# A change to a kernel

A Trainium2 kernel in raw Bass. Each change is traced through the code before it is run; then its result is given, and at the end why.

## The inputs

The reference program's inputs, by name, type and shape:

~~~text
x: float32 [1, 2048, 256]
ctx_2048: float32 [1, 1601, 512]
mask_S_fk1: float32 [2048]
mask_S_fk0: float32 [2048]
L0_xattn_Wq: float32 [256, 1024]
L0_xattn_Wk: float32 [512, 1024]
L0_xattn_Wv: float32 [512, 1024]
L0_xattn_Wo: float32 [1024, 256]
L0_xattn_bo: float32 [256]
L0_xattn_token_indices_A: int32 [2]
L0_xattn_token_indices_B: int32 [2]
L1_xattn_wq: float32 [256, 256]
L1_xattn_wk: float32 [512, 64]
L1_xattn_wv: float32 [512, 64]
L1_xattn_wo: float32 [256, 256]
L1_xattn_norm_w: float32 [256]
L2_xattn_Wq: float32 [256, 1024]
L2_xattn_Wk: float32 [512, 1024]
L2_xattn_Wv: float32 [512, 1024]
L2_xattn_Wo: float32 [1024, 256]
L2_xattn_bo: float32 [256]
L2_xattn_token_indices_A: int32 [2]
L2_xattn_token_indices_B: int32 [2]
L3_xattn_Wq: float32 [256, 1024]
L3_xattn_Wk: float32 [512, 1024]
L3_xattn_Wv: float32 [512, 1024]
L3_xattn_Wo: float32 [1024, 256]
L3_xattn_bo: float32 [256]
L3_xattn_token_indices_A: int32 [2]
L3_xattn_token_indices_B: int32 [2]
~~~

## The kernel

This version passes the check below. Parts that the changes do not touch are left out, as marked.

~~~python
from contextlib import ExitStack
import numpy as np
import concourse.bass as bass
from concourse import mybir
from concourse.alu_op_type import AluOpType as ALU
F32 = mybir.dt.float32
F32R = mybir.dt.float32r
I32 = mybir.dt.int32
ACT = mybir.ActivationFunctionType
AX = mybir.AxisListType
P128 = 128
BIG, HEADS, D = 3, 16, 64
GROUPS, D1 = 4, 16
ROUNDS = HEADS // GROUPS
NQ, NK, C, CC = 2048, 1601, 256, 512
PAIRS = HEADS // 2
QT, KT = NQ // P128, -(-NK // P128)
KREST = NK - (KT - 1) * P128
KP = NK + 1
KCH = [(0, 402), (402, 400), (802, 400), (1202, 400)]
JQ = NQ // 512
CT, CCT = C // P128, CC // P128
SUNITS = QT * len(KCH)
# ... lines 24 to 28 left out
MROW = 3 * QD + D1
NP = 7
HU = KT * JQ
# ... lines 32 to 38 stand in the diff
GSTEPS = range(0, KT - 2)
def rows_of(t):
    return KREST if t == KT - 1 else P128
def words(ap):
    return ap.bitcast(F32)
def part(n, j, parts=4):
    return range(n * j // parts, n * (j + 1) // parts)
# ... lines 46 to 52 left out
def s_tiles(h, g, u):
    if g >= ROW_STEP:
        v = u + (JQ * len(PV[ROW_STEP + 1]) if g > ROW_STEP else 0)
        return 2, (part(SUNITS, v, HU) if h + 2 < HEADS else range(0))
    v = JQ * sum(len(PV[i + 1]) for i in range(g)) + u
    if h + 1 >= HEADS:
# ... lines 59 to 66 stand in the diff
    return None
def takes_row(h, g, u):
    return g == ROW_STEP and u == 0 and h + 1 < HEADS
# ... lines 70 to 77 left out
def g_s_units(t):
# ... lines 79 to 81 left out
    return list(range(a * SUNITS // len(GSTEPS), (a + 1) * SUNITS // len(GSTEPS)))
def ring_order():
    out = []
    for l in range(BIG):
# ... lines 86 to 92 stand in the diff
                    if takes_row(h, g, u):
                        out.append(("m", first + h + 1, 0))
                    if o_item(h, g, u) is not None:
                        out.append(("o", l * PAIRS + (h - 3) // 2, o_item(h, g, u)))
                    ahead, tiles = s_tiles(h, g, u)
                    out += [("s", first + h + ahead, i) for i in tiles]
                if takes_sums(h, g):
                    out += [("z", first + h - 1, c) for c in range(2)]
        out += [("z", first + HEADS - 1, c) for c in range(2)]
# ... lines 102 to 105 left out
DVE_AT = {}
for _k in RING:
    if _k[0] != "z":
        DVE_AT[_k] = len(DVE_AT) + 1
# ... lines 110 to 112 left out
    for qd in range(QUADS):
# ... lines 114 to 118 left out
def attention_layers(nc, a):
    with ExitStack() as ctx:
        base = 16512
        def at(name, shape, offset, dt=F32):
            return nc.alloc_sbuf_tensor_at(name, shape, dt, offset=offset)
        def sem(name):
            return ctx.enter_context(nc.semaphore(name))
# ... lines 126 to 142 left out
        xacc = at("xacc", [128, CT, NQ], o)
# ... lines 144 to 147 left out
        QS = [at(f"QS{b}", [128, NQ], o + 8192 * b, F32R) for b in range(3)]
# ... lines 149 to 151 left out
        KS = [at(f"KS{b}", [128, KP], o + 6432 * b, F32R) for b in range(3)]
        o += 3 * 6432
        gwq = at("gwq", [128, CT, 128], o - 6432)
        gwo = at("gwo", [128, C], o - 6432 + 1024)
        KX = [at(f"KX{b}", [128, KP], o + 6432 * b, F32R) for b in range(2)]
        o += 2 * 6432
# ... lines 158 to 163 stand in the diff
        x_out = at("x_out", [128, QT, C], o)
        rawQ = at("rawQ", [128, NQ], o + 32768)
        o += 8192 * NP
        acc = [at(f"acc{b}", [128, JQ, 512], o + 8192 * b) for b in range(2)]
        wqh = at("wqh", [128, PAIRS, CT, 128], o, F32R)
# ... lines 169 to 177 stand in the diff
        Zs = at("Zs", [128, 2, 512], o + 4096)
        R = at("R", [128, 2, 512], o + 8192)
        o += 12288
        wo = [at(f"wo{b}", [128, C], o + 1024 * b) for b in range(2)]
        o += 2048
        o = main
        ch = at("ch", [128, CCT, KP], o, F32R)
# ... lines 185 to 200 stand in the diff
        bias_l = at("bias_l", [2, NQ], o + 16384, F32R)
        o += 26624
        wk_raw = [at(f"wk_raw{b}", [128, CCT, 128], o + 2048 * b) for b in range(2)]
# ... lines 204 to 218 stand in the diff
        GR = R[:, 0, :]
        dK = dram("k_parts", (BIG * PAIRS, 2, 2, D, KP))
        dKG = dram("gk_parts", (2, 128, KP))
        dV = dram("v_tiles", (BIG * PAIRS, 128, KT, 128))
        dWq = dram("wq_parts", (BIG, 2, 128, PAIRS, CT, 128))
        dQ = dram("q_parts", (BIG * PAIRS, 2, 128, NQ))
        dExt = dram("key_rows", (BIG, NROWS, KP))
        dBias = dram("bias_rows", (2, 2, NQ))
        def bank(name):
            return ctx.enter_context(nc.psum_tensor(name, [128, 512], F32))
        ST = [bank(f"ST{i}") for i in range(3)]
# ... lines 230 to 244 left out
        d_sv, d_bias, d_ext = sem("d_sv"), sem("d_bias"), sem("d_ext")
# ... lines 246 to 248 left out
        act_wv, dve_wv = sem("act_wv"), sem("dve_wv")
        act_wq, dve_wq = sem("act_wq"), sem("dve_wq")
        pe_k, act_k, dve_k = sem("pe_k"), sem("act_k"), sem("dve_k")
# ... lines 252 to 258 stand in the diff
        d_v = [sem(f"d_v{b}") for b in range(2)]
        d_q = [sem(f"d_q{i}") for i in range(NSTG)]
        act_xh, dve_xl = sem("act_xh"), sem("dve_xl")
        pe_q, act_qh, act_qw, pool_ql = sem("pe_q"), sem("act_qh"), sem("act_qw"), sem("pool_ql")
        pe_s, pe_m, pe_o, pe_z = sem("pe_s"), sem("pe_m"), sem("pe_o"), sem("pe_z")
        dve_ss, act_z = sem("dve_ss"), sem("act_z")
        dve_m = sem("dve_m")
        pe_st, act_p, pe_pv = sem("pe_st"), sem("act_p"), sem("pe_pv")
# ... lines 267 to 273 left out
        gpe_q, gact_q, gdve_q = sem("gpe_q"), sem("gact_q"), sem("gdve_q")
        gpe_o, gdve_x = sem("gpe_o"), sem("gdve_x")
        gd_q = sem("gd_q")
# ... lines 277 to 279 left out
        gpe_st, gact_p, gpe_pv = sem("gpe_st"), sem("gact_p"), sem("gpe_pv")
# ... lines 281 to 283 left out
        def wait(eng, s, value):
            if value > 0:
                eng.wait_ge(s, value)
# ... lines 287 to 302 left out
        def wait_ring(eng, at):
# ... lines 304 to 308 left out
            else:
                eng.wait_ge(dve_ss, DVE_AT[kind, n, i])
        def wait_added(eng, H, t):
            if t == 0:
                t = 1
            wait(eng, dve_a, added_by(dve_tiles, H, t))
            wait(eng, pool_a, added_by(pool_tiles, H, t))
        def added_by(tiles, H, t):
            mine = tiles(H % HEADS)
            return adds_before(tiles, H) + 2 * (mine.index(t) + 1) if t in mine else 0
# ... lines 319 to 325 stand in the diff
            for i in range(2):
                h = QT // 2 * 128
                sp.dma_start(x_land[i][:, :, :], a["x"][i * h:(i + 1) * h, :].rearrange("(t p) c -> p t c", p=128))\
# ... lines 329 to 334 left out
            for l in range(BIG):
                sp.dma_start(tok_i[:, l, :], a["tok"][l, :, :]).then_inc(d_tok, 16)
                sp.dma_start(bo[:, l, :], a["bo"][l, :, :]).then_inc(d_small, 16)
            sp.dma_start(nw[:, :], a["nw"][:, :]).then_inc(d_small, 16)
            def load_wk(m):
                src = (a["gwk"], a["gwv"])[m] if m < 2 else a["wk"][m - 2, :, :, :]
# ... lines 341 to 346 stand in the diff
                load_wk(m)
            for u in range(2):
                load_wv(u)
# ... lines 350 to 352 left out
            sp.dma_start(dBias[:, 0, :], words(bias_h[:, :])).then_inc(d_bias, 16)
            sp.dma_start(dBias[:, 1, :], words(bias_l[:, :])).then_inc(d_bias, 16)
# ... lines 355 to 365 left out
            def store_k(m):
                b, parts = m % 2, (skh, skl)
                for r in range(2):
# ... lines 369 to 372 left out
                    if m == 0:
                        sp.dma_start(dKG[r, :, :], words(parts[r][b][:, :])).then_inc(d_k[b], 16)
# ... lines 375 to 385 left out
            for qd in range(QUADS):
                if qd < BIG:
                    sp.wait_ge(dve_ext, qd + 1)
                    sp.dma_start(dExt[qd, 0:4, :], words(ext[1:NROWS, :])).then_inc(d_ext, 16)
                    sp.dma_start(dExt[qd, 4:5, :], words(ext[0:1, :])).then_inc(d_ext, 16)
                sp.wait_ge(act_v, KT * (qd + 1))
                for w in range(4):
                    sp.dma_start(dV[4 * qd + w, :, :, :], sv[:, w, :, :]).then_inc(d_sv, 16)
                for i in range(4):
                    store_k(2 + 4 * qd + i)
                    next_wk(2 + 4 * qd + i)
                    u, n = 4 * qd + 4 + i, 4 * qd + i
                    if u + 2 < BIG * PAIRS:
                        sp.wait_ge(dve_wv, u + 1)
                        load_wv(u + 2)
                    sp.wait_ge(dve_wq, n + 1)
                    sp.dma_start(dWq[n // PAIRS, 0, :, n % PAIRS, :, :], words(wqs_h[n % 2][:, :, :])).then_inc(d_wqo[n % 2], 16)
# ... lines 403 to 408 stand in the diff
            sp.wait_ge(d_ext, 32 * BIG)
# ... lines 410 to 428 stand in the diff
            def load_head_qx(H):
                e = H % 2 * D
                for r in range(2):
                    sp.dma_start(words(QX[H % 2][r * D:r * D + D, :]), dQ[H // 2, r, e:e + D, :]).then_inc(d_x[H % 2], 16)
            def load_v(n):
                sp.dma_start(Vp[n % 2][:, :, :], dV[n, :, :, :]).then_inc(d_v[n % 2], 16)
            def load_wo(n):
                sp.dma_start(wo[n % 2][:, :], a["wo"][n, :, :]).then_inc(d_wo[n % 2], 16)
            def max_row(H):
# ... lines 438 to 466 stand in the diff
                            load_head_q(H)
                            load_head_qx(H)
# ... lines 469 to 492 stand in the diff
                for i, r in enumerate(order):
                    rows = QD if i < 3 else D1
                    src = (hi, lo)[r]
                    sp.dma_start(words(to[i * QD:i * QD + rows, :]), src[0:rows, :]).then_inc(done, 16)
            def group_q(h):
# ... lines 498 to 500 left out
                elif h >= 2:
                    sp.wait_ge(gpe_st, (h - 1) * GUNITS)
                q = slice(g * QD, g * QD + QD)
                stack(GQ[h % 2], words(Q4hi[q, :]), words(Q4lo[q, :]), (0, 1, 0, 1), gd_q)
            def group_max(h):
                sp.wait_ge(gdve_mrow, h + 1)
                sp.dma_start(words(GQ[h % 2][MROW:MROW + 1, :]).rearrange("o (t p) -> o t p", p=128),
                             words(mrow[:, :])).then_inc(gd_m, 16)
            def group_layer():
                sp.wait_ge(pe_st, HU * HEADS)
# ... lines 511 to 513 left out
                for g in range(GROUPS):
                    k = slice(g * QD, g * QD + QD)
                    stack(KG[g], dKG[0, k, :], dKG[1, k, :], (0, 0, 1, 1), gd_k)
                for h in range(HEADS):
                    group_q(h)
                    if h % GROUPS == 0 and h + GROUPS < HEADS:
                        sp.dma_start(gwq[:, :, :], a["gwq"][h // GROUPS + 1, :, :, :]).then_inc(gd_wq, 16)
                    group_max(h)
# ... lines 522 to 528 stand in the diff
                    head(l, h)
                if l == 0:
                    group_layer()
            for t in range(0, QT, 4):
# ... lines 533 to 535 left out
            sp.wait_ge(d_out, 16 * QT // 4)
        @block.gpsimd
        def _(gp):
            gp.memset(ident[:, :], 0.0).then_inc(pool_set, 1)
            gp.wait_ge(pool_set, 1)
            gp.affine_select(out=ident[:, :], in_=ident[:, :], compare_op=ALU.not_equal, fill=1.0, base=0,
                             pattern=[[-1, 128]], channel_multiplier=1).then_inc(pool_set, 1)
            gp.memset(ones[:, :], 1.0).then_inc(pool_set, 1)
            gp.iota(row_no[:, 0:1], [[0, 1]], base=0, channel_multiplier=1).then_inc(pool_set, 1)
            gp.wait_ge(pool_set, 4)
            gp.wait_ge(d_bias, 32)
            gp.memset(sv[64:128, :, KT - 1, :], 0.0).then_inc(pool_sv, 1)
            gp.wait_ge(pool_sv, 1)
            gp.wait_ge(act_g, 4)
            gp.memset(Vg[:, :, :].rearrange("p t (g d) -> p (t g) d", g=GROUPS)[:, :, D1:QD], 1.0).then_inc(pool_vg, 1)
            def divide(H, j):
                c, r, e = j // 2, slice(64 * (j % 2), 64 * (j % 2) + 64), H % 2
                gp.wait_ge(dve_r, 2 * H + c + 1)
                gp.wait_ge(act_o, 2 * H + c + 1)
                wait(gp, pe_o, 8 * (H // 2))
                wait(gp, pool_on, 4 * H + j)
                gp.tensor_tensor(On[64 * e:64 * e + 64, j * 512:(j + 1) * 512], Oraw[r, c, :], R[r, c, :], ALU.mult)\
                    .then_inc(pool_on, 1)
            def head(H):
                first = adds_before(pool_tiles, H)
                for t in range(3, KT):
                    k = rows_of(t)
                    if H % HEADS > 0 and t in (7, 8, 9, 10):
                        if H % HEADS + 1 < HEADS:
                            gp.wait_ge(pool_a, first + 2 * (t - 3))
                        divide(H - 1, t - 7)
                        gp.wait_ge(pool_on, 4 * H - 3 + t - 7)
                    if t not in pool_tiles(H % HEADS):
                        continue
                    for c in range(2):
                        q = slice(2 * c, 2 * c + 2)
                        out = acc[H % 2][0:k, q, :]
                        gp.wait_ge(act_p, HU * H + JQ * t + 2 * c + 2)
                        if t == 3:
                            gp.wait_ge(dve_a, added_by(dve_tiles, H, 2) - 1 + c)
                        else:
                            gp.wait_ge(pool_a, first + 2 * (t - 4) + c + 1)
                        gp.tensor_tensor(out, out, P[0:k, slot(H, t), q, :], ALU.add).then_inc(pool_a, 1)
            def group_divide(h):
                g = h % GROUPS
                gp.wait_ge(gdve_r, h + 1)
                if g == 0 and h > 0:
                    gp.wait_ge(gpe_o, 8 * (h // GROUPS))
                for j in range(JQ):
                    q = slice(j * QD, j * QD + QD)
                    gp.tensor_tensor(On[g * QD:g * QD + QD, j * 512:(j + 1) * 512], Oraw[q, h % 2, :], GR[q, :],
                                     ALU.mult).then_inc(gpool_on, 1)
            def group_layer():
                gp.wait_ge(pe_st, HU * HEADS)
                gp.wait_ge(pool_on, 4 * HEADS)
                for k in KG:
                    gp.memset(words(k[3 * QD:4 * QD, :]), 1.0).then_inc(pool_ones, 1)
                for h in range(HEADS):
# ... lines 594 to 601 stand in the diff
                for j in range(JQ):
                    divide(l * HEADS + HEADS - 1, j)
# ... lines 604 to 606 left out
        def _(pe):
# ... lines 608 to 647 left out
            for qd in range(QUADS):
                pe.wait_ge(dve_wv, 4 * qd + 4)
# ... lines 650 to 660 left out
            def s_tile(H, i):
                at = RING_AT["s", H, i]
                if i == 0:
                    pe.wait_ge(d_s[H % 3], 64 * (H // 3 + 1))
# ... lines 665 to 668 left out
            def transpose_max(H):
                at = RING_AT["m", H, 0]
                pe.wait_ge(dve_m, H + 1)
                wait_ring(pe, at)
                pe.transpose(SS[at % 3][0:QT, 0:128], negm[:, :], ident[:, :]).then_inc(pe_m, 1)
            def scores(H, t, j):
                n, k = HU * H + JQ * t + j, rows_of(t)
# ... lines 676 to 681 stand in the diff
                pe.matmul(bank, KS[H % 3][0:MXROW + 1, t * 128:t * 128 + k], QS[H % 3][0:MXROW + 1, q],
                          start=False, stop=True).then_inc(pe_st, 1)
            def values(H, t):
                k, e, n = rows_of(t), H % 2, H // 2
                if t == 0:
                    pe.wait_ge(d_v[n % 2], 16 * (n // 2 + 1))
                    wait(pe, act_o, 2 * H)
# ... lines 689 to 692 left out
                last.then_inc(pe_pv, 1)
            def sums(H):
                wait_added(pe, H, KT - 1)
                for c in range(2):
# ... lines 697 to 701 left out
                    last.then_inc(pe_z, 1)
            def output(n, i):
# ... lines 704 to 709 left out
                pe.matmul(SS[at % 3][:, :], wo[n % 2][:, ct * 128:(ct + 1) * 128], On[:, j * 512:(j + 1) * 512],
                          start=True, stop=True).then_inc(pe_o, 1)
            def q_phase(l):
                H0 = l * HEADS
                wait(pe, act_p, HU * H0)
                pe.wait_ge(d_wq, 32 * (l + 1))
                for q in range(QITEMS):
                    n, p, j = QITEMS * l + q, q // JQ, slice(q % JQ * 512, q % JQ * 512 + 512)
                    if p == 0:
                        pe.wait_ge(dve_xl, JQ * l + q + 1)
                    if q >= 3:
                        pe.wait_ge(act_qw, n - 2)
                    bank = ST[q % 3][:, :]
                    for ct in range(CT):
                        pe.matmul(bank, wqh[:, p, ct, :], xh[:, ct, j], start=ct == 0, stop=False)
                        pe.matmul(bank, wqh[:, p, ct, :], xl[:, ct, j], start=False, stop=False)
                        last = pe.matmul(bank, wql[:, p, ct, :], xh[:, ct, j], start=False, stop=ct == CT - 1)
# ... lines 727 to 734 stand in the diff
            def head(l, h):
                H = l * HEADS + h
                for g in range(STEPS):
                    for u, (on, t, j) in enumerate(units(h, g)):
# ... lines 739 to 746 left out
                    pe.wait_ge(act_p, HU * H + JQ * (PV[g][-1] + 1))
# ... lines 748 to 751 left out
            def end(l):
# ... lines 753 to 755 left out
            def group_project(rnd):
                pe.wait_ge(gd_wq, 16 * (rnd + 1))
                for j in range(JQ):
# ... lines 759 to 761 left out
                    last.then_inc(gpe_q, 1)
            def group_s(h, i):
                if i == 0:
                    pe.wait_ge(gd_q, 64 * (h + 1))
                    wait(pe, gdve_mrow, h)
                if i >= len(GS):
                    pe.wait_ge(gdve_s, h * SUNITS + i - len(GS) + 1)
                else:
                    wait(pe, gdve_s, h * SUNITS)
# ... lines 771 to 773 left out
                pe.matmul(GS[i % len(GS)][:, 0:w], GQ[h % 2][0:MROW, qt * 128:(qt + 1) * 128],
                          KG[h % GROUPS][0:MROW, o:o + w], start=True, stop=True).then_inc(gpe_s, 1)
            def group_transpose_max(h):
                pe.wait_ge(gdve_m, h + 1)
                pe.transpose(SS[0][0:QT, 0:128], negm[:, :], ident[:, :]).then_inc(gpe_m, 1)
            def group_sums(h):
                pe.wait_ge(gact_o, h + 1)
                wait(pe, gact_z, h)
                pe.matmul(GZB[:, :], sel[:, :], Oraw[:, h % 2, :], start=True, stop=True).then_inc(gpe_z, 1)
            def group_attend(h, bank_free=lambda j: None):
                g, other = h % GROUPS, h + 1 < HEADS
                def scores(t, j):
                    k = rows_of(t)
                    if t > 0:
                        pe.wait_ge(gact_p, h * GUNITS + JQ * (t - 1) + j + 1)
                    pe.matmul(GST[j][0:k, :], KG[g][0:MROW + 1, t * 128:t * 128 + k],
                              GQ[h % 2][0:MROW + 1, j * 512:(j + 1) * 512], start=True, stop=True).then_inc(gpe_st, 1)
# ... lines 791 to 816 left out
            def group_output(rnd):
                pe.wait_ge(gd_wo, 16 * (rnd + 1))
                for i in range(CT * JQ):
                    ct, j = i % CT, i // CT
                    if ct == 0:
                        pe.wait_ge(gpool_on, 4 * GROUPS * rnd + 4 * (GROUPS - 1) + j + 1)
                    if i >= 4:
                        pe.wait_ge(gdve_x, 8 * rnd + i - 3)
                    pe.matmul(GST[i % 4][:, :], gwo[:, ct * 128:(ct + 1) * 128], On[:, j * 512:(j + 1) * 512],
                              start=True, stop=True).then_inc(gpe_o, 1)
                pe.wait_ge(gdve_x, 8 * rnd + 8)
            def all_p(h):
                pe.wait_ge(gact_p, (h + 1) * GUNITS)
            def group_layer():
                pe.wait_ge(dve_ss, DVE_AT["o", PAIRS - 1, 7])
# ... lines 832 to 845 left out
                for h in range(HEADS):
                    if h % GROUPS == 3 and h + 1 < HEADS:
                        all_p(h - 1)
                        rnd = h // GROUPS + 1
                        group_project(rnd)
                        group_attend(h, lambda j: pe.wait_ge(gdve_q, 4 * rnd + j + 1))
# ... lines 852 to 865 left out
            pe.wait_ge(dve_ss, DVE_AT["o", BIG * PAIRS - 1, 7])
            for t in range(QT):
                if t >= 3:
                    pe.wait_ge(dve_out, t - 2)
                for ct in range(CT):
                    last = pe.transpose(ST[t % 3][:, ct * 128:(ct + 1) * 128], xacc[:, ct, t * 128:(t + 1) * 128],
                                        ident[:, :])
                last.then_inc(pe_out, 1)
        @block.scalar
# ... lines 875 to 880 stand in the diff
                     PB[BEFORE_AT["x", i, 0] % 8][:, :].rearrange("p (t c q) -> p c t q", t=2, c=2)).then_inc(act_set, 1)
            for t in range(KT):
                bank, k = PB[BEFORE_AT["c", t, 0] % 8][:, :].rearrange("p (c k) -> p c k", c=CCT), rows_of(t)
                act.wait_ge(pe_set, QT // 2 + t + 1)
                copy(ch[:, :, t * 128:t * 128 + k], bank[:, :, 0:k]).then_inc(act_set, 1)
            copy(ch[:, :, NK:KP], bank[:, :, KREST - 1:KREST]).then_inc(act_set, 1)
            def split_wk(m):
                act.wait_ge(d_wk[m % 2], 16 * (m // 2 + 1))
                wait(act, pe_k, 4 * (m - 1))
                copy(wkh[m % 2][:, :, :], wk_raw[m % 2][:, :, :]).then_inc(act_wk, 1)
            def split_wv(u):
                act.wait_ge(d_wv[u % 2], 16 * (u // 2 + 1))
                wait(act, pe_v, KT * (u // 4))
                copy(wvh[:, :, u % 4, :], wv_raw[u % 2][:, :, :]).then_inc(act_wv, 1)
            def split_wq(n):
                act.wait_ge(d_wqr[n % 2], 16 * (n // 2 + 1))
                wait(act, d_wqo[n % 2], 32 * (n // 2))
                copy(wqs_h[n % 2][:, :, :], wq_raw[n % 2][:, :, :]).then_inc(act_wq, 1)
            def take_k(m):
                for c, (o, w) in enumerate(KCH):
                    act.wait_ge(pe_k, 4 * m + c + 1)
                    bank = PB[BEFORE_AT["k", m, c] % 8]
                    if m == 1:
                        copy(vt[:, o:o + w], bank[:, 0:w]).then_inc(act_k, 1)
                    else:
                        if c == 0 and m >= 2:
                            wait(act, d_k[m % 2], k_stored(m - 2))
                        copy(skh[m % 2][:, o:o + w], bank[:, 0:w]).then_inc(act_k, 1)
# ... lines 909 to 923 left out
            for qd in range(QUADS):
                wait(act, d_sv, 64 * qd)
                for t in range(KT):
                    k = rows_of(t)
                    act.wait_ge(pe_v, KT * qd + t + 1)
                    copy(sv[0:k, :, t, :], PB[BEFORE_AT["v", qd, t] % 8][0:k, :].rearrange("k (w d) -> k w d", w=4))\
                        .then_inc(act_v, 1)
                for i in range(4):
                    m, u, n = 2 + 4 * qd + i, 4 * qd + 4 + i, 4 * qd + i
                    take_k(m)
                    if m + 2 < NW:
                        split_wk(m + 2)
# ... lines 936 to 942 stand in the diff
                    act.wait_ge(pe_pv, at - NP + 1)
# ... lines 944 to 949 stand in the diff
                    act.activation(P[0:k, slot(H, t), j, :], ST[n % 3][0:k, :], ACT.Exp, scale=SCALE).then_inc(act_p, 1)
            def take_o(H):
                act.wait_ge(pe_pv, KT * (H + 1))
                for c in range(2):
                    if H % HEADS > 0:
                        act.wait_ge(pool_on, 4 * H - 2 + 2 * c)
                    copy(Oraw[:, c, :], OAB[c][:, :]).then_inc(act_o, 1)
            def take_z(H):
                for c in range(2):
                    act.wait_ge(pe_z, 2 * H + c + 1)
# ... lines 960 to 981 stand in the diff
                H = l * HEADS + h
                for g in range(STEPS):
                    if takes_sums(h, g - 1):
                        take_z(H - 1)
                    for on, t, j in units(h, g):
# ... lines 987 to 994 stand in the diff
                    act.wait_ge(gpe_q, 4 * rnd + j + 1)
                    if rnd > 0 and j == 0:
                        act.wait_ge(gd_q, GROUPS * 64 * rnd)
                    copy(Q4hi[:, j * 512:(j + 1) * 512], GST[j][:, :]).then_inc(gact_q, 1)
            def group_take_z(h):
                act.wait_ge(gpe_z, h + 1)
                wait(act, gdve_r, h)
                copy(Z, GZB[:, :]).then_inc(gact_z, 1)
            def group_attend(h):
                for t in range(KT):
                    k = rows_of(t)
                    for j in range(JQ):
                        u = JQ * t + j
                        act.wait_ge(gpe_st, h * GUNITS + u + 1)
# ... lines 1009 to 1017 left out
                copy(Oraw[:, h % 2, :], GOB[:, :]).then_inc(gact_o, 1)
                group_take_z(h)
            def group_layer():
                act.wait_ge(dve_ss, DVE_AT["o", PAIRS - 1, 7])
# ... lines 1022 to 1043 left out
        def _(dve):
# ... lines 1045 to 1052 left out
            for t in range(KT):
                bank, k = PB[BEFORE_AT["c", t, 0] % 8][:, :].rearrange("p (c k) -> p c k", c=CCT), rows_of(t)
                dve.wait_ge(act_set, QT // 2 + t + 1 + (t == KT - 1))
                q = slice(t * 128, t * 128 + k)
                dve.tensor_tensor(cl[:, :, q], bank[:, :, 0:k], ch[:, :, q], ALU.subtract).then_inc(dve_cl, 1)
# ... lines 1058 to 1077 left out
            def key_rows(l):
                if l == 0:
                    dve.wait_ge(pool_set, 4)
                    dve.wait_ge(d_tok, 16 * BIG)
# ... lines 1082 to 1104 left out
                wait(dve, d_ext, 32 * l)
# ... lines 1106 to 1108 left out
            for u in range(2):
                split_wv(u)
            take_k(0)
# ... lines 1112 to 1117 stand in the diff
                for i in range(4):
                    m, u, n = 2 + 4 * qd + i, 4 * qd + 4 + i, 4 * qd + i
                    take_k(m)
                    if m + 2 < NW:
                        split_wk(m + 2)
# ... lines 1123 to 1128 stand in the diff
                dve.tensor_reduce(mpart[H % 2][:, i // len(KCH), c:c + 1], SS[RING_AT["s", H, i] % 3][:, 0:w],
                                  AX.X, ALU.max).then_inc(dve_ss, 1)
            def head_max(H):
                dve.wait_ge(dve_ss, DVE_AT["s", H, SUNITS - 1])
                wait(dve, pe_m, H)
                dve.tensor_reduce(negm[:, :], mpart[H % 2][:, :, :], AX.X, ALU.max, negate=True).then_inc(dve_m, 1)
            def max_row(H):
                dve.wait_ge(pe_m, H + 1)
                wait(dve, d_m, 16 * H)
                dve.tensor_copy(mrow[:, :], SS[RING_AT["m", H, 0] % 3][0:QT, 0:128]).then_inc(dve_ss, 1)
            def add(H, t):
                k = rows_of(t)
                for c in range(2):
                    q = slice(2 * c, 2 * c + 2)
                    out = acc[H % 2][0:k, q, :]
                    dve.wait_ge(act_p, HU * H + JQ * t + 2 * c + 2)
                    if t == 1:
                        wait(dve, pe_z, 2 * (H - 1))
# ... lines 1147 to 1150 left out
            def reciprocals(H, c):
                dve.wait_ge(act_z, 2 * H + c + 1)
                wait(dve, pool_on, 4 * H)
                dve.reciprocal(R[:, c, :], Zs[:, c, :]).then_inc(dve_r, 1)
            def add_output(n, i):
                dve.wait_ge(pe_o, 8 * n + i + 1)
                x, bank = xacc[:, i % CT, i // CT * 512:i // CT * 512 + 512], SS[RING_AT["o", n, i] % 3]
                if n % PAIRS == 0:
                    dve.wait_ge(d_small, 16 * (BIG + 1))
                    dve.scalar_tensor_tensor(x, bank[:, :], bo[:, n // PAIRS, i % CT:i % CT + 1], x, ALU.add, ALU.add)\
                        .then_inc(dve_ss, 1)
                else:
# ... lines 1163 to 1177 stand in the diff
                    for u in range(len(units(h, g))):
                        if takes_row(h, g, u):
                            max_row(H + 1)
                        if o_item(h, g, u) is not None:
                            add_output(l * PAIRS + (h - 3) // 2, o_item(h, g, u))
# ... lines 1183 to 1196 left out
            def end(l):
                H, n = l * HEADS + HEADS - 1, l * PAIRS + PAIRS - 1
                for c in range(2):
# ... lines 1200 to 1205 stand in the diff
                    dve.wait_ge(gact_q, 4 * rnd + j + 1)
                    dve.tensor_tensor(Q4lo[:, q], GST[j][:, :], Q4hi[:, q], ALU.subtract).then_inc(gdve_q, 1)
            def group_s_max(h, i):
                w = KCH[i % len(KCH)][1]
                if i == 0:
                    wait(dve, gdve_m, h)
                dve.wait_ge(gpe_s, h * SUNITS + i + 1)
                dve.tensor_reduce(mpart[0][:, i // len(KCH), i % len(KCH):i % len(KCH) + 1], GS[i % len(GS)][:, 0:w],
                                  AX.X, ALU.max).then_inc(gdve_s, 1)
            def group_max(h):
                dve.wait_ge(gdve_s, (h + 1) * SUNITS)
                dve.tensor_reduce(negm[:, :], mpart[0][:, :, :], AX.X, ALU.max, negate=True).then_inc(gdve_m, 1)
                dve.wait_ge(gpe_m, h + 1)
                wait(dve, gd_m, 16 * h)
                dve.tensor_copy(mrow[:, :], SS[0][0:QT, 0:128]).then_inc(gdve_mrow, 1)
            def group_reciprocals(h):
                dve.wait_ge(gact_z, h + 1)
                wait(dve, gpool_on, 4 * h)
# ... lines 1224 to 1231 left out
            def group_add(rnd):
                for i in range(CT * JQ):
                    ct, j = i % CT, i // CT
# ... lines 1235 to 1240 stand in the diff
                                      None, ALU.mult).then_inc(dve_sel, 1)
                for j in range(JQ):
                    dve.wait_ge(pe_sq, j + 1)
                    dve.tensor_scalar(rawQ[:, j * 512:(j + 1) * 512], GB[j][:, :], 1.0 / C, EPS, ALU.mult, ALU.add)\
                        .then_inc(dve_var, 1)
                for j in range(JQ):
                    q = slice(j * 512, (j + 1) * 512)
# ... lines 1248 to 1273 left out
            for t in range(QT):
                dve.wait_ge(pe_out, t + 1)
                dve.tensor_copy(x_out[:, t, :], ST[t % 3][:, 0:C]).then_inc(dve_out, 1)
# ... lines 1277 to 1331 left out
~~~

## The check

Each version is built for the chip and then run in the instruction-level simulator with its race detector on. The run must end, and the outputs must be finite and agree with the reference within bounds. A version can fail by a data race, a semaphore race, a deadlock, NaN or inf, wrong values, a read of memory that it has not written, or a refusal by the build. The simulator fills memory that was never written with NaN and refuses most reads of bytes that still belong to an earlier tile.

## Change 1, to the kernel above

~~~diff
--- before.py
+++ after.py
@@ -32,7 +32,9 @@
 QITEMS = PAIRS * JQ
 SROWS = D + 4
 MXROW = SROWS
-NSTG = 5
+NSTG = 11
+S_FROM, S_TO = 10, 26
+ROW_ITEM = S_TO + 1
 QUADS = BIG * PAIRS // 4
 NW = BIG * PAIRS + 2
 GUNITS = KT * JQ
@@ -59,8 +61,7 @@
         return 1, range(0)
     return 1, (part(SUNITS, v, BEFORE_ROW) if h == 0 else part(SUNITS, HU - BEFORE_ROW + v, HU))
 def q_tiles(q):
-    first = 10
-    return part(SUNITS, q - first, QITEMS - first) if q >= first else range(0)
+    return part(SUNITS, q - S_FROM, S_TO - S_FROM) if S_FROM <= q < S_TO else range(0)
 def o_item(h, g, u):
     if h % 2 == 1 and h >= 3 and g < 2 and u % 2 == 0:
         return 4 * g + u // 2
@@ -86,7 +87,8 @@
         first = l * HEADS
         for q in range(QITEMS):
             out += [("s", first, i) for i in q_tiles(q)]
-        out.append(("m", first, 0))
+            if q == ROW_ITEM:
+                out.append(("m", first, 0))
         for h in range(HEADS):
             for g in range(STEPS):
                 for u in range(len(units(h, g))):
@@ -158,6 +160,7 @@
         Vp = [at(f"Vp{b}", [128, KT, 128], o + 6656 * b) for b in range(2)]
         o += 2 * 6656
         P = at("P", [128, NP, JQ, 512], o)
+        staging = [o + 32768 + 4096 * i for i in range(NSTG - 5)]
         xh = at("xh", [128, CT, NQ], o, F32R)
         xl = at("xl", [128, CT, NQ], o + 16384, F32R)
         PG = [at(f"PG{i}", [128, 512], o + 2048 * i) for i in range(16)]
@@ -169,9 +172,9 @@
         wql = at("wql", [128, PAIRS, CT, 128], o + 8192, F32R)
         xq = at("xq", [128, CT, NQ], o)
         o += 16384
-        sth = [at(f"sth{i}", [128, 512], o + 4096 * i, F32R) for i in range(NSTG)]
-        stl = [at(f"stl{i}", [128, 512], o + 4096 * i + 2048, F32R) for i in range(NSTG)]
-        stw = [at(f"stw{i}", [128, 512], o + 4096 * i + 2048) for i in range(NSTG)]
+        staging = [o + 4096 * i for i in range(5)] + staging
+        stq = [at(f"stq{i}", [128, 2, 512], b, F32R) for i, b in enumerate(staging)]
+        stw = [at(f"stw{i}", [128, 512], b) for i, b in enumerate(staging)]
         On = at("On", [128, NQ], o)
         o += 8192
         Oraw = at("Oraw", [128, 2, 512], o)
@@ -185,16 +188,24 @@
         o += 25632
         cl = at("cl", [128, CCT, KP], o, F32R)
         o += 25632
+        skh = [at(f"skh{b}", [128, KP], o + 12864 * b, F32R) for b in range(2)]
+        skl = [at(f"skl{b}", [128, KP], o + 12864 * b + 6432, F32R) for b in range(2)]
+        o += 2 * 12864
+        wq_raw = [at(f"wq_raw{b}", [128, CT, 128], o + 1024 * b) for b in range(2)]
+        wqs_h = [at(f"wqs_h{b}", [128, CT, 128], o + 2048 + 1024 * b, F32R) for b in range(2)]
+        wqs_l = [at(f"wqs_l{b}", [128, CT, 128], o + 4096 + 1024 * b, F32R) for b in range(2)]
+        o += 6144
+        x_land = [at(f"x_land{i}", [128, QT // 2, C], o + 8192 * i) for i in range(2)]
+        vt = at("vt", [128, KP], o)
+        o += 16384
         c_land = at("c_land", [128, KT, CC], o)
         key, hit, hit2 = (at(n, [NROWS, KP], o + 6432 * i) for i, n in enumerate(("key", "hit", "hit2")))
         ext = at("ext", [NROWS, KP], o + 3 * 6432, F32R)
         o += 26624
-        x_land = [at(f"x_land{i}", [128, QT // 2, C], o + 8192 * i) for i in range(2)]
-        vt = at("vt", [128, KP], o)
-        o += 16384
-        skh = [at(f"skh{b}", [128, KP], o + 12864 * b, F32R) for b in range(2)]
-        skl = [at(f"skl{b}", [128, KP], o + 12864 * b + 6432, F32R) for b in range(2)]
-        o += 2 * 12864
+        wv_raw = [at(f"wv_raw{b}", [128, CCT, 128], o + 2048 * b) for b in range(2)]
+        wvh = at("wvh", [128, CCT, 4, 128], o + 4096, F32R)
+        wvl = at("wvl", [128, CCT, 4, 128], o + 4096 + 8192, F32R)
+        o += 4096 + 16384
         sv = at("sv", [128, 4, KT, 128], o)
         msk = at("msk", [2, NQ], o)
         bias_h = at("bias_h", [2, NQ], o + 8192, F32R)
@@ -204,15 +215,7 @@
         wkh = [at(f"wkh{b}", [128, CCT, 128], o + 4096 + 2048 * b, F32R) for b in range(2)]
         wkl = [at(f"wkl{b}", [128, CCT, 128], o + 8192 + 2048 * b, F32R) for b in range(2)]
         o += 12288
-        wv_raw = [at(f"wv_raw{b}", [128, CCT, 128], o + 2048 * b) for b in range(2)]
-        wvh = at("wvh", [128, CCT, 4, 128], o + 4096, F32R)
-        wvl = at("wvl", [128, CCT, 4, 128], o + 4096 + 8192, F32R)
-        o += 4096 + 16384
-        wq_raw = [at(f"wq_raw{b}", [128, CT, 128], o + 1024 * b) for b in range(2)]
-        wqs_h = [at(f"wqs_h{b}", [128, CT, 128], o + 2048 + 1024 * b, F32R) for b in range(2)]
-        wqs_l = [at(f"wqs_l{b}", [128, CT, 128], o + 4096 + 1024 * b, F32R) for b in range(2)]
-        o += 6144
-        KG = [KX[0], KX[1], KS[0], KS[1]]
+        KG = [KS[1], KX[0], KS[0], KX[1]]
         GQ = [QX[0], QX[1]]
         Q4hi, Q4lo = QS[0], QS[1]
         Z = Zs[:, 0, :]
@@ -252,7 +255,6 @@
         pe_g, act_g = sem("pe_g"), sem("act_g")
         pe_v, act_v = sem("pe_v"), sem("act_v")
         dve_bias, dve_tok, dve_ext = sem("dve_bias"), sem("dve_tok"), sem("dve_ext")
-        sp_go = sem("sp_go")
         d_wq, d_wo, d_m = sem("d_wq"), [sem(f"d_wo{b}") for b in range(2)], sem("d_m")
         d_s = [sem(f"d_s{b}") for b in range(3)]
         d_x = [sem(f"d_x{b}") for b in range(2)]
@@ -319,7 +321,9 @@
         def k_stored(m):
             return 32 + 64 * (m // 2) if m % 2 == 0 else 64 * (m // 2)
         def slot(H, t):
-            return (KT * H + t) % NP
+            return (KT * (H % HEADS) + t) % NP
+        def q_stored(l, q):
+            return 16 * (l * len(range(q % NSTG, QITEMS, NSTG)) + q // NSTG + 1)
         block = ctx.enter_context(nc.Block())
         @block.sync
         def _(sp):
@@ -341,6 +345,8 @@
                 sp.dma_start(wk_raw[m % 2][:, :, :], src[:, :, :]).then_inc(d_wk[m % 2], 16)
             def load_wv(u):
                 sp.dma_start(wv_raw[u % 2][:, :, :], a["wv"][u, :, :, :]).then_inc(d_wv[u % 2], 16)
+            def load_wq(l, r):
+                sp.dma_start(words((wqh, wql)[r][:, :, :, :]), dWq[l, r, :, :, :, :]).then_inc(d_wq, 16)
             def load_wq_raw(n):
                 sp.dma_start(wq_raw[n % 2][:, :, :], a["wq"][n, :, :, :]).then_inc(d_wqr[n % 2], 16)
             for m in range(2):
@@ -403,6 +409,10 @@
                     sp.dma_start(dWq[n // PAIRS, 1, :, n % PAIRS, :, :], words(wqs_l[n % 2][:, :, :])).then_inc(d_wqo[n % 2], 16)
                     if n + 2 < BIG * PAIRS:
                         load_wq_raw(n + 2)
+                    if n == BIG * PAIRS - 2:
+                        sp.wait_ge(d_sv, 64 * QUADS)
+                        load_wq(0, 0)
+                        load_wq(0, 1)
             sp.wait_ge(d_k[0], k_stored(NW - 2))
             sp.wait_ge(d_k[1], k_stored(NW - 1))
             sp.wait_ge(d_sv, 64 * QUADS)
@@ -410,19 +420,18 @@
             sp.wait_ge(act_g, 4)
             for b in range(2):
                 sp.wait_ge(d_wqo[b], 32 * (BIG * PAIRS // 2))
-            sp.sem_inc(sp_go, 1)
             def load_head_k(H):
                 b, n = H % 3, H // 2
                 sp.dma_start(words(KS[b][0:D, :]), dK[n, H % 2, 0, :, :]).then_inc(d_s[b], 16)
                 sp.dma_start(words(KS[b][D:D + NROWS, :]), dExt[H // HEADS, :, :]).then_inc(d_s[b], 16)
-                sp.dma_start(words(QS[b][D:SROWS, :]), dBias.rearrange("m r q -> (m r) q")).then_inc(d_s[b], 16)
+            def load_head_b(H):
+                sp.dma_start(words(QS[H % 3][D:SROWS, :]), dBias.rearrange("m r q -> (m r) q")).then_inc(d_s[H % 3], 16)
             def load_head_kx(H):
                 sp.dma_start(words(KX[H % 2][:, :]), dK[H // 2, H % 2, :, :, :].rearrange("r d k -> (r d) k"))\
                     .then_inc(d_x[H % 2], 16)
             def wait_q(H):
-                for i in range(JQ):
-                    n = JQ * (H // 2) + i
-                    sp.wait_ge(d_q[n % NSTG], 32 * (n // NSTG + 1))
+                for q in range(JQ * (H // 2 % PAIRS), JQ * (H // 2 % PAIRS) + JQ):
+                    sp.wait_ge(d_q[q % NSTG], q_stored(H // HEADS, q))
             def load_head_q(H):
                 e = H % 2 * D
                 sp.dma_start(words(QS[H % 3][0:D, :]), dQ[H // 2, 1, e:e + D, :]).then_inc(d_s[H % 3], 16)
@@ -438,29 +447,25 @@
                 sp.wait_ge(dve_ss, DVE_AT["m", H, 0])
                 sp.dma_start(words(QS[H % 3][MXROW:MXROW + 1, :]).rearrange("o (t p) -> o t p", p=128),
                              words(mrow[:, :])).then_inc(d_m, 16)
+            def first_loads():
+                for H in range(3):
+                    load_head_k(H)
+                    load_head_b(H)
+                for H in range(2):
+                    load_head_kx(H)
+                for n in range(2):
+                    load_v(n)
+                    load_wo(n)
             def q_phase(l):
                 H0, n0 = l * HEADS, l * PAIRS
-                wait(sp, pe_z, 2 * H0)
-                for r, to in ((0, wqh), (1, wql)):
-                    sp.dma_start(words(to[:, :, :, :]), dWq[l, r, :, :, :, :]).then_inc(d_wq, 16)
-                wait(sp, pe_st, HU * H0)
-                for H in range(H0, H0 + 3):
-                    load_head_k(H)
-                for H in range(H0, H0 + 2):
-                    load_head_kx(H)
-                wait(sp, pe_pv, KT * H0)
-                for n in range(n0, n0 + 2):
-                    load_v(n)
-                wait(sp, pe_o, 8 * n0)
-                for n in range(n0, n0 + 2):
-                    load_wo(n)
+                if l == 2:
+                    sp.wait_ge(pe_z, 2 * H0)
+                    load_wq(l, 1)
                 for q in range(QITEMS):
                     n = QITEMS * l + q
-                    p, j, i = n0 + q // JQ, slice(q % JQ * 512, q % JQ * 512 + 512), n % NSTG
-                    sp.wait_ge(act_qh, n + 1)
-                    sp.dma_start(dQ[p, 1, :, j], words(sth[i][:, :])).then_inc(d_q[i], 16)
                     sp.wait_ge(pool_ql, n + 1)
-                    sp.dma_start(dQ[p, 0, :, j], words(stl[i][:, :])).then_inc(d_q[i], 16)
+                    sp.dma_start(dQ[n0 + q // JQ, :, :, q % JQ * 512:q % JQ * 512 + 512].rearrange("r d q -> d r q"),
+                                 words(stq[q % NSTG][:, :, :])).then_inc(d_q[q % NSTG], 16)
                     if q == 6:
                         wait_q(H0)
                         for H in range(H0, H0 + 2):
@@ -469,24 +474,34 @@
                     if q == 12:
                         wait_q(H0 + 2)
                         load_head_q(H0 + 2)
-                max_row(H0)
+                    if q == ROW_ITEM:
+                        max_row(H0)
+                if l == 2:
+                    sp.wait_ge(pe_o, 8 * n0)
+                    load_wo(n0 + 1)
             def head(l, h):
-                H = l * HEADS + h
+                H, end = l * HEADS + h, (BIG if l > 0 else 1) * HEADS
                 if h + 1 < HEADS:
                     max_row(H + 1)
+                elif H + 1 < end:
+                    sp.wait_ge(pe_z, 2 * H)
+                    load_wq(l + 1, 0)
                 sp.wait_ge(pe_st, HU * (H + 1))
+                if H + 3 < end:
+                    load_head_k(H + 3)
+                    load_head_b(H + 3)
                 if h + 3 < HEADS:
-                    load_head_k(H + 3)
                     wait_q(H + 3)
                     load_head_q(H + 3)
+                if H + 2 < end:
+                    load_head_kx(H + 2)
                 if h + 2 < HEADS:
-                    load_head_kx(H + 2)
                     wait_q(H + 2)
                     load_head_qx(H + 2)
-                if h % 2 == 1 and h + 4 < HEADS:
+                if h % 2 == 1 and H + 4 < end:
                     sp.wait_ge(pe_pv, KT * (H + 1))
                     load_v(H // 2 + 2)
-                if h % 2 == 1 and h >= 3 and h + 2 < HEADS:
+                if h % 2 == 1 and h >= 3 and H + 2 < end:
                     sp.wait_ge(pe_o, 8 * (H // 2))
                     load_wo(H // 2 + 1)
             def stack(to, hi, lo, order, done):
@@ -522,7 +537,27 @@
                     if h % GROUPS == 1 and h > GROUPS:
                         sp.wait_ge(gpe_o, 8 * (h // GROUPS))
                         sp.dma_start(gwo[:, :], a["gwo"][h // GROUPS, :, :]).then_inc(gd_wo, 16)
-                sp.wait_ge(gdve_x, 8 * ROUNDS)
+                    if h == HEADS - 3:
+                        sp.wait_ge(gpe_q, 4 * ROUNDS)
+                        for r in range(2):
+                            load_wq(1, r)
+                        for n in range(PAIRS, PAIRS + 2):
+                            load_v(n)
+                            load_wo(n)
+                    if h == HEADS - 2:
+                        load_head_k(HEADS)
+                    if h == HEADS - 1:
+                        load_head_kx(HEADS)
+                sp.wait_ge(gpe_st, (HEADS - 1) * GUNITS)
+                load_head_k(HEADS + 2)
+                sp.wait_ge(gpe_st, HEADS * GUNITS)
+                sp.wait_ge(gd_q, 64 * HEADS)
+                for H in range(HEADS, HEADS + 3):
+                    load_head_b(H)
+                load_head_kx(HEADS + 1)
+                sp.wait_ge(gpe_o, 8 * ROUNDS)
+                load_head_k(HEADS + 1)
+            first_loads()
             for l in range(BIG):
                 q_phase(l)
                 for h in range(HEADS):
@@ -594,8 +629,9 @@
                     group_divide(h)
             for l in range(BIG):
                 for n in range(QITEMS * l, QITEMS * (l + 1)):
+                    i = n % QITEMS % NSTG
                     gp.wait_ge(act_qw, n + 1)
-                    gp.tensor_tensor(stl[n % NSTG][:, :], stw[n % NSTG][:, :], sth[n % NSTG][:, :], ALU.subtract)\
+                    gp.tensor_tensor(stq[i][:, 0, :], stw[i][:, :], stq[i][:, 1, :], ALU.subtract)\
                         .then_inc(pool_ql, 1)
                 for h in range(HEADS):
                     head(l * HEADS + h)
@@ -676,6 +712,9 @@
                 if t == 0 and j == 0:
                     pe.wait_ge(d_x[H % 2], 48 * (H // 2 + 1))
                     pe.wait_ge(d_m, 16 * (H + 1))
+                u = n % (HU * HEADS)
+                if u < 3:
+                    pe.wait_ge(act_qw, QITEMS * (H // HEADS) + max(i for i in range(QITEMS) if i % 3 == n % 3) + 1)
                 wait(pe, act_p, n - 2)
                 bank, q = ST[n % 3][0:k, :], slice(j * 512, (j + 1) * 512)
                 pe.matmul(bank, KX[H % 2][:, t * 128:t * 128 + k], QX[H % 2][:, q], start=True, stop=False)
@@ -727,8 +766,8 @@
                     last.then_inc(pe_q, 1)
                     for i in q_tiles(q):
                         s_tile(H0, i)
-                transpose_max(H0)
-                pe.wait_ge(act_qw, QITEMS * (l + 1))
+                    if q == ROW_ITEM:
+                        transpose_max(H0)
                 for t in PV[0]:
                     for j in range(JQ):
                         scores(H0, t, j)
@@ -875,6 +914,14 @@
         def _(act):
             def copy(out, in_):
                 return act.activation(out, in_, ACT.Copy)
+            def wait_stored(l, slots):
+                for i in slots:
+                    act.wait_ge(d_q[i], q_stored(l, max(range(i, QITEMS, NSTG))))
+            def split_x(l, j):
+                if l == 0 and j == 0:
+                    act.wait_ge(d_ext, 32 * BIG)
+                q = slice(j * 512, j * 512 + 512)
+                copy(xh[:, :, q], xacc[:, :, q]).then_inc(act_xh, 1)
             for i in range(QT // 2):
                 act.wait_ge(pe_set, i + 1)
                 copy(xacc[:, :, 2 * i * 128:(2 * i + 2) * 128].rearrange("p c (t q) -> p c t q", t=2),
@@ -936,7 +983,8 @@
                     if u < BIG * PAIRS:
                         split_wv(u)
                     split_wq(n)
-            act.wait_ge(sp_go, 1)
+                    if qd == QUADS - 1:
+                        split_x(0, i)
             def exps(H, t):
                 at = KT * H + t
                 if at % (KT * HEADS) >= NP:
@@ -944,6 +992,8 @@
                     wait_added(act, (at - NP) // KT, (at - NP) % KT)
                 else:
                     act.wait_ge(pe_q, QITEMS * (H // HEADS + 1))
+                    if t >= 4:
+                        wait_stored(H // HEADS, range(5 + 2 * (t - 4), 7 + 2 * (t - 4)))
                 for j in range(JQ):
                     n, k = HU * H + JQ * t + j, rows_of(t)
                     act.wait_ge(pe_st, n + 1)
@@ -960,22 +1010,24 @@
                     copy(Zs[:, c, :], SS[RING_AT["z", H, c] % 3][:, :]).then_inc(act_z, 1)
             def q_phase(l):
                 H0 = l * HEADS
-                wait(act, pe_pv, KT * H0)
                 if l > 0:
+                    act.wait_ge(pe_pv, KT * H0)
                     wait_added(act, H0 - 1, KT - 1)
-                for j in range(JQ):
-                    if l == 1:
-                        act.wait_ge(gdve_x, 8 * (ROUNDS - 1) + 2 * j + 2)
-                    elif l > 1:
-                        act.wait_ge(dve_ss, DVE_AT["o", l * PAIRS - 1, 2 * j + 1])
-                    q = slice(j * 512, j * 512 + 512)
-                    copy(xh[:, :, q], xacc[:, :, q]).then_inc(act_xh, 1)
+                    for j in range(JQ):
+                        if l == 1:
+                            act.wait_ge(gdve_x, 8 * (ROUNDS - 1) + 2 * j + 2)
+                        else:
+                            act.wait_ge(dve_ss, DVE_AT["o", l * PAIRS - 1, 2 * j + 1])
+                        split_x(l, j)
+                else:
+                    act.wait_ge(d_sv, 64 * QUADS)
                 for q in range(QITEMS):
-                    n = QITEMS * l + q
+                    n, i = QITEMS * l + q, q % NSTG
                     act.wait_ge(pe_q, n + 1)
-                    wait(act, d_q[n % NSTG], 32 * (n // NSTG))
-                    copy(sth[n % NSTG][:, :], ST[q % 3][:, :]).then_inc(act_qh, 1)
-                    copy(stw[n % NSTG][:, :], ST[q % 3][:, :]).then_inc(act_qw, 1)
+                    if q >= NSTG:
+                        act.wait_ge(d_q[i], q_stored(l, q - NSTG))
+                    copy(stq[i][:, 1, :], ST[q % 3][:, :]).then_inc(act_qh, 1)
+                    copy(stw[i][:, :], ST[q % 3][:, :]).then_inc(act_qw, 1)
                 for t in PV[0]:
                     exps(H0, t)
             def head(l, h):
@@ -987,8 +1039,7 @@
                         if j == 0:
                             exps(H + on, t)
                 if h == 0:
-                    for i in range(NSTG):
-                        act.wait_ge(d_q[i], 32 * len(range(i, QITEMS * (l + 1), NSTG)))
+                    wait_stored(l, range(5))
                 take_o(H)
             def group_hi(rnd):
                 for j in range(JQ):
@@ -1112,6 +1163,10 @@
             for m in range(2):
                 split_wk(m + 2)
                 split_wv(m + 2)
+            def split_x(l, j):
+                q = slice(j * 512, j * 512 + 512)
+                dve.wait_ge(act_xh, JQ * l + j + 1)
+                dve.tensor_tensor(xl[:, :, q], xacc[:, :, q], xh[:, :, q], ALU.subtract).then_inc(dve_xl, 1)
             for qd in range(QUADS):
                 if qd < BIG:
                     key_rows(qd)
@@ -1123,6 +1178,8 @@
                     if u < BIG * PAIRS:
                         split_wv(u)
                     split_wq(n)
+                    if qd == QUADS - 1:
+                        split_x(0, i)
             def s_max(H, i):
                 dve.wait_ge(pe_s, SUNITS * H + i + 1)
                 w, c = KCH[i % len(KCH)][1], i % len(KCH)
@@ -1163,15 +1220,14 @@
                     dve.tensor_tensor(x, bank[:, :], x, ALU.add).then_inc(dve_ss, 1)
             def q_phase(l):
                 H0 = l * HEADS
-                for j in range(JQ):
-                    q = slice(j * 512, j * 512 + 512)
-                    dve.wait_ge(act_xh, JQ * l + j + 1)
-                    dve.tensor_tensor(xl[:, :, q], xacc[:, :, q], xh[:, :, q], ALU.subtract).then_inc(dve_xl, 1)
+                if l > 0:
+                    split_x(l, JQ - 1)
                 for q in range(QITEMS):
                     for i in q_tiles(q):
                         s_max(H0, i)
-                head_max(H0)
-                max_row(H0)
+                    if q == ROW_ITEM:
+                        head_max(H0)
+                        max_row(H0)
             def head(l, h):
                 H = l * HEADS + h
                 for g in range(STEPS):
@@ -1200,6 +1256,8 @@
                     reciprocals(H, c)
                 for i in range(8):
                     add_output(n, i)
+                    if l == 1 and i % 2 == 1 and i > 1:
+                        split_x(l + 1, (i - 3) // 2)
             def group_lo(rnd):
                 for j in range(JQ):
                     q = slice(j * 512, (j + 1) * 512)
@@ -1235,6 +1293,8 @@
                     dve.wait_ge(gpe_o, 8 * rnd + i + 1)
                     x = xacc[:, ct, j * 512:(j + 1) * 512]
                     dve.tensor_tensor(x, GST[i % 4][:, :], x, ALU.add).then_inc(gdve_x, 1)
+                    if rnd == ROUNDS - 1 and i % 2 == 1 and i > 1:
+                        split_x(1, (i - 3) // 2)
             def group_layer():
                 for j in range(GROUPS):
                     dve.tensor_scalar(sel[:, j * QD:(j + 1) * QD], ones[:, 0:QD], ident[:, j * QD + D1:j * QD + D1 + 1],
~~~

### Trace

1. The diff in order.
   - Constants and ring: `NSTG` goes from 5 to 11; head 0's s tiles run in items 10..25 and its "m" entry sits at item 27.
   - Staging: six new slots at `P+32768`; `stq` holds lo and hi together, and `stw` aliases its first half.
   - Setup buffers are reordered; `KG` is renamed; `sp_go` is dropped; `slot` becomes relative to the layer.
   - SP: `load_wq(0,·)` moves into setup; one DMA stores each item; K, bias, V, wo and wq loads run ahead across layers and in `group_layer`.
   - Pool uses `stq`. PE gets a wait on `act_qw` for units 0..2 only.
   - ACT and DVE: `split_x` moves earlier, and `wait_stored` is added.

2. Item counts. Slots 0..9 serve three items per layer (0, 11, 22 up to 9, 20, 31) and slot 10 serves two. One DMA adds 16, so `q_stored(l,q)` is 16·(l·count + q//11 + 1): item 11 of layer 0 is 32, and item 0 of layer 1 is 16·(3+1)=64. ACT at item 11 waits for `q_stored(l, 0)`, the earlier store of slot 0. Items 0..10 of a later layer have no such wait, but the previous layer's `wait_stored(l, range(5))` covers 0..4 and `range(5 + 2*(t-4), 7 + 2*(t-4))` at t=4,5,6 covers 5..10. Nothing is missed.

3. The combined store. ACT writes hi to `stq[i][:,1]` and raw to `stw`; Pool waits on `act_qw` and subtracts in place into half 0. SP waits on `pool_ql`, which follows both ACT copies. `"r d q -> d r q"` gives [128,2,512] on both sides, with r=0 lo and r=1 hi, as before. The partition is dim 0 of the SBUF side, so the access is legal.

4. Staging inside P. P is 7·8192=57344 bytes; slots 5..10 take 32768..57344, which is P slots 4..6. `xh` and `xl` take P slots 0..3. With the new `slot`, a layer's first seven exps go to slots 0..6 in order. t<4 waits for all `pe_q` of the layer, and t=4..6 also waits for the stores of exactly the two staging slots beneath. Later layers write staging only after `pe_pv` and `wait_added`. Closed.

5. Is an ST bank reused too early now that the wait for all `act_qw` is gone? HU·HEADS=832, so n%3 shifts by one per layer. For u<3 the wait is for the last item with i%3==n%3: 30, 31 or 29. From u=3 on, `wait(pe, act_p, n - 2)` covers the bank. Closed.

6. Setup aliasing. The line setting `main` is left out; taking it as just before `QS`, with `QX` two 8192-byte buffers, the offsets are: KS 40960, KX 60256, Vp 73120, P 86432, acc 143776, staging 160160, wo 180640..182688. The new setup layout is: ch 0, cl 25632, sk 51264, wq 76992, x_land/vt 83136, c_land/key/ext 99520, wv 126144, sv 146624, wk 173248..185536. The reorder preserves the setup total.

7. `xh` and `xl`, 86432..119200, lie over x_land, vt, key, hit, hit2 and the start of ext. `split_x(0,0)` waits for `d_ext` 96, so all ext stores and the DVE work before them are over; x_land, c_land and vt were consumed through `pe_set` and act_g long before. `load_wq(0,·)`, 143776..160160, lies over the tail of wvl and over sv: SP has waited for act_v 78 and `d_sv` 384, and no `split_wv` runs at qd=5, because u≥24. Staging 5..10 lies over ext's tail and the wv buffers, which are finished too. Staging 0..4 lies over sv, wk_raw and wkh: ACT waits for `d_sv`, and its last `take_k(25)` waited for every `pe_k`.

8. Is dWq[0] stored before it is loaded at n=22? `split_wq(n)` waits for `d_wqo[n%2]` at 32·(n//2). At `dve_wq` 23 the even stores through 20 and odd stores through 19 have landed, provided DVE's hidden half follows `act_wq`. Items 0..7 are therefore done.

9. PE may now start `q_phase(0)` while the last K results leave PSUM. Could item 0 overwrite an unread PB bank? PE needs `d_wq` 32, issued at n=22 after `store_k(24)`, so m≤24 appears evacuated. Items 1..3 wait for `dve_xl` 2..4; the fourth follows `take_k(25)` on both ACT and DVE. Only m=25's four banks against ST[0..2] remain. The BEFORE order and PB list are left out. With the prefix 8+13+4+4+4=33 and 29 per quad, the last four would be positions 203..206, banks 3..6, outside the first three. SS is first used at item 10, after item 3's wait. No printed line shows a collision, but this remains the residual doubt.

10. Row at item 27. Tiles: 4 per item, 64 by item 25. PE transposes at 27 after DVE's `head_max`; SP's `max_row` at 27 waits for that alone. ACT at 27 needs the store of item 16. PE's s tiles at 10 need `load_head_q` issued after SP item 6. No cycle.

11. Cross-layer loads, layer 1 to 2. At h=13, `load_head_k(32)` goes to KS[2] after head 29. At h=15, `load_wq(2,0)` into acc[0] waits for `pe_z` 62, the sums of head 30; `load_wq(2,1)` waits for 64. V: `load_v(16)` and `load_v(17)` wait for heads 29 and 31. wo: 15, 16, then 17 after `pe_o` 128. `d_s` stays at 64 per head and `d_x` at 48.

12. Loads in `group_layer`. Head 16 uses KS[1]=KG[0], last read by head 12; `group_q(14)` waited for 13·GUNITS. KX[0]=KG[1] is loaded at h=15 after 14·GUNITS. KS[0]=KG[2] follows 15, and KX[1]=KG[3] follows 16. KS[2] holds gwq and gwo and is loaded after `gpe_o` 32. Bias rows in QS follow `gd_q` 1024, so Q4hi and Q4lo are consumed. wq loads over xq follow `gpe_q` 16, the last projection.

13. Early `split_x` on DVE. In the last `group_add`, i=3 waits for `act_xh` 5; ACT needs `gdve_x` 26, given at i=1. i=5 and i=7 work likewise, and j=3 is in `q_phase`. In `end(1)`, i=3 waits on ACT, which needs output 1. Neither side waits forward. xl over PG is safe because `gpe_o` follows the last value products.

14. Weighing. Every alias and count examined closes. The riskiest new access is PE's first q item against setup banks; `pe.wait_ge(d_wq, 32 * (l + 1))` with `dve_xl` closes it as far as the bank order can be inferred. The forecast is a pass, with a PSUM race as the main alternative.

Verdict before the run: it passes the check (chance of passing: 77 in 100).

### Result

The version passed the check. It also gave the right result on a Trainium2 chip.

## Why change 1 passed

A near version read memory that it had not written, or went out of bounds:

~~~text
RuntimeError: Attempt to read data for sbuf tensor stq0_138 (id: 95) accessed memory that's potentially conflicting with
  - sth0_105 (line 125, 
~~~

From that version to this one:

~~~diff
--- before.py
+++ after.py
@@ -174,8 +174,6 @@
         o += 16384
         staging = [o + 4096 * i for i in range(5)] + staging
-        sth = [at(f"sth{i}", [128, 512], b, F32R) for i, b in enumerate(staging)]
-        stl = [at(f"stl{i}", [128, 512], b + 2048, F32R) for i, b in enumerate(staging)]
-        stw = [at(f"stw{i}", [128, 512], b + 2048) for i, b in enumerate(staging)]
-        stq = [at(f"stq{i}", [128, 2, 512], b) for i, b in enumerate(staging)]
+        stq = [at(f"stq{i}", [128, 2, 512], b, F32R) for i, b in enumerate(staging)]
+        stw = [at(f"stw{i}", [128, 512], b) for i, b in enumerate(staging)]
         On = at("On", [128, NQ], o)
         o += 8192
@@ -468,5 +466,5 @@
                     sp.wait_ge(pool_ql, n + 1)
                     sp.dma_start(dQ[n0 + q // JQ, :, :, q % JQ * 512:q % JQ * 512 + 512].rearrange("r d q -> d r q"),
-                                 stq[q % NSTG][:, ::-1, :]).then_inc(d_q[q % NSTG], 16)
+                                 words(stq[q % NSTG][:, :, :])).then_inc(d_q[q % NSTG], 16)
                     if q == 6:
                         wait_q(H0)
@@ -634,5 +632,5 @@
                     i = n % QITEMS % NSTG
                     gp.wait_ge(act_qw, n + 1)
-                    gp.tensor_tensor(stl[i][:, :], stw[i][:, :], sth[i][:, :], ALU.subtract)\
+                    gp.tensor_tensor(stq[i][:, 0, :], stw[i][:, :], stq[i][:, 1, :], ALU.subtract)\
                         .then_inc(pool_ql, 1)
                 for h in range(HEADS):
@@ -1029,5 +1027,5 @@
                     if q >= NSTG:
                         act.wait_ge(d_q[i], q_stored(l, q - NSTG))
-                    copy(sth[i][:, :], ST[q % 3][:, :]).then_inc(act_qh, 1)
+                    copy(stq[i][:, 1, :], ST[q % 3][:, :]).then_inc(act_qh, 1)
                     copy(stw[i][:, :], ST[q % 3][:, :]).then_inc(act_qw, 1)
                 for t in PV[0]:
~~~

The store is the easiest place to break. One DMA now reads both halves of a staging slot under a new name, `words(stq[q % NSTG][:, :, :])`. The simulator counts bytes as belonging to the tensor that wrote them last, and refuses most reads through another allocation at the same address, this DMA's among them. That rule comes from the check's statement and the message.

The near version wrote hi through `sth` and lo through `stl`, then read `stq[q % NSTG][:, ::-1, :]`. Nothing wrote `stq`, and that DMA is its only printed reader. The message names `stq0_138` against `sth0_105`.

Here `copy(stq[i][:, 1, :], ST[q % 3][:, :])` writes half 1. Pool's `gp.tensor_tensor(stq[i][:, 0, :], stw[i][:, :], stq[i][:, 1, :], ALU.subtract)` writes half 0, taking those bytes back from `stw`, which covers only the first 2048. ACT wrote `stw`, so Pool's read of it is under its own name too. `sp.wait_ge(pool_ql, n + 1)` orders the DMA after both writes, since Pool waits on `act_qw`, raised after both copies.

By addresses, the near version's reversed read also took lo, then hi, in the right order behind the same wait, so its fault is likely the checker's only (on a chip: not run).

The trace in hindsight. The forecast was right. Step 3 decided it for the store: it names who writes each half, the in-place subtraction and the wait on `pool_ql`. It argues order and layout, and never says that the bytes must be written under the name `stq`, the point on which the near version failed. Step 14 put the greatest risk on PE's first q item instead. Step 1 is wrong in one word: `KG` is not renamed, since the name stays and the same four buffers are listed in a new order, as step 12 reads them. Steps 6 and 7 rest on an assumed `main` and `QX` size, step 8 on DVE's unprinted `split_wq`, step 9 on a guessed BEFORE order, and step 13's PG claim on left-out value products. The pass leaves step 9's PSUM doubt without a reported conflict in the simulator; the right chip result is consistent with that but does not prove the order.

To carry over. When separate buffers are merged so that one DMA can read them through a new overlapping allocation, check that every byte read was last written under that same allocation's name, as well as that the writes are ordered before the read.
